# Phase 1 of the two-layer GNN kernel: edge comparisons and indexing moved ahead of the tile loop, with table clears and first loads reordered

A Trainium2 kernel in raw Bass, reviewed for correctness before it was run.

## The reference

~~~python
import numpy as np
import jax
import jax.numpy as jnp
def _softmax(x, axis=-1):
    return jax.nn.softmax(x, axis=axis)
def _gelu(x):
    return jax.nn.gelu(x, approximate=True)
def _silu(x):
    return jax.nn.silu(x)
def _sigmoid(x):
    return jax.nn.sigmoid(x)
def _layernorm(x, axis=-1, eps=1e-05):
    m = jnp.mean(x, axis=axis, keepdims=True)
    v = jnp.var(x, axis=axis, keepdims=True)
    return (x - m) / jnp.sqrt(v + eps)
def _scatter_add(tgt, idx, src, axis=0):
    return tgt.at[idx].add(src)
def _segment_sum(src, seg, n):
    return jax.ops.segment_sum(src, seg, n)
kernel_name = 'mk_gnn_preln_d2_gnn_r8_8e4a7e'
def setup_inputs(seed: int=0):
    np.random.seed(seed)
    _w = jnp.asarray
    def _rec_inputs():
        import jax
        import jax.numpy as jnp
        _gk = jax.random.key(seed)
        x = -0.0002117 + 1 * jax.random.normal(jax.random.fold_in(_gk, 1), (3125, 1024), jnp.float32)
        src = jax.random.randint(jax.random.fold_in(_gk, 2), (50000,), 0, 3125, jnp.int32)
        dst = jax.random.randint(jax.random.fold_in(_gk, 3), (50000,), 0, 3125, jnp.int32)
        _o = jnp.argsort(dst, stable=True)
        src = src[_o]
        dst = dst[_o]
        return (x, src, dst)
    x, src, dst = _rec_inputs()
    def _L0_gnn_setup():
        import jax, jax.numpy as jnp
        import numpy as np
        N = 3125
        E = 50000
        H = 4
        C = 256
        D_IN = 1024
        NEG_SLOPE = 0.2
        key = jax.random.key(seed)
        k1, k2, k3, k4, k5, k6 = jax.random.split(key, 6)
        x = jax.random.normal(k1, (N, D_IN), dtype=jnp.float32)
        edge_index = jax.random.randint(k2, (2, E), 0, N, dtype=jnp.int64)
        scale = 1.0 / np.sqrt(D_IN)
        W = jax.random.normal(k3, (D_IN, H * C), dtype=jnp.float32) * scale
        att_src = jax.random.normal(k4, (H, C), dtype=jnp.float32) * 0.1
        att_dst = jax.random.normal(k5, (H, C), dtype=jnp.float32) * 0.1
        bias = jax.random.normal(k6, (H * C,), dtype=jnp.float32) * 0.01
        return {'x': x, 'edge_index': edge_index, 'W': W, 'att_src': att_src, 'att_dst': att_dst, 'bias': bias}
    _L0_gnn_all = _L0_gnn_setup()
    _L0_gnn_in = {k: v for k, v in _L0_gnn_all.items() if k in ('W', 'att_src', 'att_dst', 'bias')}
    del _L0_gnn_all
    def _L1_gnn_setup():
        import jax, jax.numpy as jnp
        import numpy as np
        NEG_SLOPE = 0.1
        EPS = 1e-05
        key = jax.random.key(seed)
        k1, k2, k3, k4, k5 = jax.random.split(key, 5)
        N, E, DIN, DOUT = (1250, 20000, 1024, 1024)
        x = jax.random.normal(k1, (N, DIN), dtype=jnp.float32)
        W = jax.random.normal(k2, (DIN, DOUT), dtype=jnp.float32) * 0.02
        a = jax.random.normal(k3, (1, 2 * DOUT), dtype=jnp.float32) * 0.02
        src = jax.random.randint(k4, (E,), 0, N, dtype=jnp.int64)
        dst = jax.random.randint(k5, (E,), 0, N, dtype=jnp.int64)
        return {'x': x, 'W': W, 'a': a, 'src': src, 'dst': dst}
    _L1_gnn_all = _L1_gnn_setup()
    _L1_gnn_in = {k: v for k, v in _L1_gnn_all.items() if k in ('W', 'a')}
    del _L1_gnn_all
    return {'x': x, 'src': src, 'dst': dst, 'L0_gnn_W': _L0_gnn_in['W'], 'L0_gnn_att_src': _L0_gnn_in['att_src'], 'L0_gnn_att_dst': _L0_gnn_in['att_dst'], 'L0_gnn_bias': _L0_gnn_in['bias'], 'L1_gnn_W': _L1_gnn_in['W'], 'L1_gnn_a': _L1_gnn_in['a']}
def reference(x, src, dst, L0_gnn_W, L0_gnn_att_src, L0_gnn_att_dst, L0_gnn_bias, L1_gnn_W, L1_gnn_a):
    import jax
    import jax.numpy as jnp
    def _L0_gnn_ref(x, edge_index, W, att_src, att_dst, bias):
        import jax, jax.numpy as jnp
        import numpy as np
        N = 3125
        E = 50000
        H = 4
        C = 256
        D_IN = 1024
        NEG_SLOPE = 0.2
        xp = (x @ W).reshape(N, H, C)
        a_src = jnp.einsum('nhc,hc->nh', xp, att_src)
        a_dst = jnp.einsum('nhc,hc->nh', xp, att_dst)
        loops = jnp.arange(N, dtype=edge_index.dtype)
        src = jnp.concatenate([edge_index[0], loops])
        dst = jnp.concatenate([edge_index[1], loops])
        e = jax.nn.leaky_relu(a_src[src] + a_dst[dst], NEG_SLOPE)
        m = jax.ops.segment_max(e, dst, num_segments=N)
        ee = jnp.exp(e - m[dst])
        z = jax.ops.segment_sum(ee, dst, num_segments=N)
        alpha = ee / z[dst]
        msgs = xp[src] * alpha[:, :, None]
        out = jax.ops.segment_sum(msgs, dst, num_segments=N)
        out = out.reshape(N, H * C) + bias
        return jax.nn.relu(out)
    def _L1_gnn_ref(x, W, a, src, dst):
        import jax, jax.numpy as jnp
        import numpy as np
        NEG_SLOPE = 0.1
        EPS = 1e-05
        N = x.shape[0]
        d = W.shape[1]
        h = x @ W
        a_l, a_r = (a[0, :d], a[0, d:])
        al = h @ a_l
        ar = h @ a_r
        e = jnp.exp(-jax.nn.leaky_relu(al[src] + ar[dst], negative_slope=NEG_SLOPE))
        rowsum = jax.ops.segment_sum(e, src, num_segments=N)
        h_prime = jax.ops.segment_sum(e[:, None] * h[dst], src, num_segments=N)
        h_prime = h_prime / (rowsum[:, None] + EPS)
        return jax.nn.elu(h_prime)
    edge_index = jnp.stack([src, dst])
    h = jnp.maximum(_layernorm(x, axis=-1), 0.0)
    x = x + _L0_gnn_ref(h, edge_index, L0_gnn_W, L0_gnn_att_src, L0_gnn_att_dst, L0_gnn_bias)
    h = jnp.maximum(_layernorm(x, axis=-1), 0.0)
    x = x + _L1_gnn_ref(h, L1_gnn_W, L1_gnn_a, src, dst)
    return x
_drawn_inputs = setup_inputs
def setup_inputs(seed=0):
    import zlib
    import numpy as np
    out = dict(_drawn_inputs(seed))
    spreads = {}
    factors = {'L0_gnn_bias': 7.729, 'L1_gnn_a': 4.539}
    for name, (base, spread) in spreads.items():
        noise = np.random.default_rng([zlib.crc32(name.encode()), seed]).standard_normal(out[name].shape)
        drawn = base * np.exp(spread * noise) if base else spread * noise
        out[name] = jnp.asarray(drawn.astype(out[name].dtype))
    for name, factor in factors.items():
        out[name] = (out[name] * factor).astype(out[name].dtype)
    return out
~~~

## The kernel before

This version passed the check below.

Parts that the change does not touch are left out, as marked.

~~~python
from contextlib import ExitStack
import concourse.bass as bass
from concourse import mybir
F32 = mybir.dt.float32
BF16 = mybir.dt.bfloat16
F16 = mybir.dt.float16
U32 = mybir.dt.uint32
I32 = mybir.dt.int32
ALU = mybir.AluOpType
ACT = mybir.ActivationFunctionType
AX_X = mybir.AxisListType.X
P = 128
N = 3125
D = 1024
H = 4
C = D // H
E = 50000
SLOPE0 = 0.2
SLOPE1 = 0.1
LN_EPS = 1e-5
SUM_EPS = 1e-5
NEG = -1.0e30
TILES = -(-N // P)
NP = TILES * P
TAIL = N - (TILES - 1) * P
KC = D // P
HALF = 512
CX = C + 1
GT = 5
G = TILES // GT
GW = GT * P
EP = 125
ER = E // EP
HALO = 49
EX = HALO + ER + HALO
OOB = float(1 << 25)
EB = 20
EARLY = 4
CMP = (HALO - 1) // (2 * EARLY)
assert TILES == G * GT and EP * ER == E and ER % (2 * EB) == 0 and CMP * 2 * EARLY == HALO - 1 and CMP % 2 == 0
def rows(table, tile, size=P):
    return table[bass.ds(tile * P, size), :]
def hold(eng, passed, sem, value):
    eng.wait_ge(sem, value)
    eng.sem_inc(passed, 1)
def build(nc, x, src, dst, w0, att_src, att_dst, bias, w1, a1, out):
    counts = nc.dram_tensor("counts", [NP * NP, 1], F32, kind="Internal").ap()
    table = nc.dram_tensor("edge_table", [NP * NP, 1], F32, kind="Internal").ap()
    table2 = table.rearrange("(d s) o -> d (s o)", s=NP)
    arow_d = nc.dram_tensor("a_src_rows", [H * TILES, P], F32, kind="Internal").ap()
    trow_d = nc.dram_tensor("dst_term_rows", [G * 2 * H * GT, P], F32, kind="Internal").ap()
    agg_d = nc.dram_tensor("attention_sums", [H, NP, CX], F32, kind="Internal").ap()
    x1_d = nc.dram_tensor("x1", [NP, D], F32, kind="Internal").ap()
    alrow_d = nc.dram_tensor("al_rows", [TILES, P], F32, kind="Internal").ap()
    ctx = ExitStack()
    with ctx:
        ident = ctx.enter_context(nc.sbuf_tensor("ident", [P, P], F32))
        crowded = ctx.enter_context(nc.sbuf_tensor("crowded", [P, 1], I32))
        with ExitStack() as both:
            xp = both.enter_context(nc.sbuf_tensor("xp", [P, TILES, H, CX], F32))
            a_src = both.enter_context(nc.sbuf_tensor("a_src", [P, TILES * H], F32))
            a_dst = both.enter_context(nc.sbuf_tensor("a_dst", [P, TILES * H], F32))
            with ExitStack() as edges:
                key = edges.enter_context(nc.sbuf_tensor("key", [P, EX], F32))
                phase1(nc, x, src, dst, w0, att_src, att_dst, table, table2, arow_d,
                       ident, xp, a_src, a_dst, key, crowded)
                any_edges(nc, table, counts, ident, key, crowded)
            phase2(nc, table2, arow_d, trow_d, agg_d, ident, xp, a_src, a_dst)
        with ExitStack() as both:
            h2 = both.enter_context(nc.sbuf_tensor("h2", [P, TILES * D], F32))
            al = both.enter_context(nc.sbuf_tensor("al", [P, TILES], F32))
            ar = both.enter_context(nc.sbuf_tensor("ar", [P, TILES], F32))
            phase3(nc, x, bias, w1, a1, agg_d, x1_d, alrow_d, ident, h2, al, ar)
            phase4(nc, table2, alrow_d, x1_d, ident, h2, ar, out)
def phase1(nc, x, src, dst, w0, att_src, att_dst, table, table2, arow_d,
           ident, xp, a_src, a_dst, key, crowded):
    ctx = ExitStack()
    with ctx:
        def sb(name, shape, dt=F32):
            return ctx.enter_context(nc.sbuf_tensor(name, shape, dt))
        def sem(name):
            return ctx.enter_context(nc.semaphore(name))
        w_sb = sb("w0_sb", [P, KC, D])
        att_bc = sb("att_bc", [P, 2, D])
        xt = [sb(f"xt{k}", [P, D]) for k in range(2)]
        ht = [sb(f"ht{k}", [P, D]) for k in range(2)]
        hT = [sb(f"hT{k}", [P, KC, P]) for k in range(2)]
# ... lines 88 to 95 left out
        a_rows = sb("a_rows", [H * TILES, P])
        neg = sb("neg", [P, 1, GW])
        e_src = sb("e_src", [P, EX], I32)
        e_dst = sb("e_dst", [P, EX], I32)
        equal = [sb(f"equal{k}", [P, HALO + ER], BF16) for k in range(2)]
        later = sb("later", [P, ER], BF16)
        before = sb("before", [P, ER], BF16)
        back = sb("back", [P, 2, ER])
        bad = sb("bad", [P, 1])
        bad_all = sb("bad_all", [P, 1])
        lnc = sb("lnc", [P, ER])
        skip = sb("skip", [P, ER])
        idx = sb("idx", [P, ER], U32)
        idx_st = [sb(f"idx_st{k}", [P, EB], U32) for k in range(2)]
        lnc_st = [sb(f"lnc_st{k}", [P, EB]) for k in range(2)]
        eps = sb("eps", [P, 1])
        tp = ctx.enter_context(nc.psum_tensor("tp", [P, KC * P], F32))
        mm = [ctx.enter_context(nc.psum_tensor(f"mm{k}", [P, D], F32)) for k in range(2)]
        edges_in = sem("edges_in")
        weights_in = sem("weights_in")
        x_in = [sem(f"x_in{k}") for k in range(2)]
        neg_set = sem("neg_set")
        ones_set = sem("ones_set")
        table_clear = sem("table_clear")
        consts = sem("consts")
        stats_done = sem("stats_done")
# ... lines 122 to 124 left out
        norm_done = sem("norm_done")
        h_done = sem("h_done")
        h_used = sem("h_used")
        hT_done = sem("hT_done")
# ... lines 129 to 139 left out
        tallied = sem("tallied")
        edge_math = sem("edge_math")
        bad_set = sem("bad_set")
        bad_done = sem("bad_done")
        bad_summed = sem("bad_summed")
        ln_in = sem("ln_in")
        ln_done = sem("ln_done")
        idx_done = sem("idx_done")
        staged = sem("staged")
        lnc_out = [sem(f"lnc_out{k}") for k in range(2)]
        passed = sem("passed_phase1")
        block = ctx.enter_context(nc.Block())
        @block.sync
        def _(sp):
            sp.sem_inc(h_done, 2)
            sp.wait_ge(pads_set, 2)
            for e_sb, e_in in ((e_dst, dst), (e_src, src)):
                near = e_in.rearrange("(p t) -> p t", t=ER)
                sp.dma_start(e_sb[0:EP, HALO:HALO + ER], near).then_inc(edges_in, 16)
                sp.dma_start(e_sb[1:EP, 0:HALO], near[0:EP - 1, ER - HALO:ER]).then_inc(edges_in, 16)
                sp.dma_start(e_sb[0:EP - 1, HALO + ER:EX], near[1:EP, 0:HALO]).then_inc(edges_in, 16)
            sp.dma_start(w_sb[:, :, :], w0.rearrange("(k p) n -> p k n", p=P)).then_inc(weights_in, 16)
            for k, att in enumerate((att_src, att_dst)):
                sp.dma_start(att_bc[:, k, :],
                             att.rearrange("h c -> (h c)").rearrange("(o n) -> o n", o=1).to_broadcast([P, D]))\
                    .then_inc(weights_in, 16)
            def load(i, k, size=P):
                hold(sp, passed, h_done, i + 1)
                sp.dma_start(xt[k][0:size, :], rows(x, i, size)).then_inc(x_in[k], 16)
            with sp.Fori(0, TILES // 2) as r:
                i = r * 2
                for k in range(2):
                    load(i + k, k)
            load(TILES - 1, 0, TAIL)
            sp.wait_ge(a_rows_done, 1)
            sp.dma_start(arow_d, a_rows[:, :]).then_inc(a_rows_out, 16)
            sp.wait_ge(a_rows_out, 16)
        @block.gpsimd
        def _(pool):
            pool.memset(neg[:, :, :], NEG).then_inc(neg_set, 1)
            pool.memset(ident[:, :], 0.0).then_inc(consts, 1)
            pool.wait_ge(consts, 1)
            pool.affine_select(out=ident[:, :], in_=ident[:, :], compare_op=ALU.not_equal, fill=1.0,
                               base=0, pattern=[[-1, P]], channel_multiplier=1).then_inc(consts, 1)
            pool.wait_ge(bad_done, 1)
            pool.partition_all_reduce(bad_all[:, :], bad[:, :], P, bass.bass_isa.ReduceOp.add)\
                .then_inc(bad_summed, 1)
            pool.wait_ge(table_clear, 16 * TILES)
            pool.wait_ge(idx_done, 1)
            pool.wait_ge(ln_done, 2)
            def write_counts(b, k):
                cols = bass.ds(b * EB, EB)
                pool.tensor_copy(idx_st[k][:, :], idx[:, cols]).then_inc(staged, 1)
                pool.tensor_copy(lnc_st[k][:, :], lnc[:, cols]).then_inc(staged, 1)
                hold(pool, passed, staged, 2 * b + 2)
                for j in range(EB):
                    pool.indirect_dma_start(
                        out=table, out_offset=bass.IndirectOffsetOnAxis(ap=idx_st[k][:, j:j + 1], axis=0),
                        in_=lnc_st[k][:, j:j + 1], in_offset=None,
                        bounds_check=NP * NP - 1, oob_is_err=False).then_inc(lnc_out[k], 16)
            blocks = ER // EB
            for k in range(2):
                write_counts(k, k)
            with pool.Fori(1, blocks // 2) as r:
                b = r * 2
                for k in range(2):
                    hold(pool, passed, lnc_out[k], b * (8 * EB))
                    write_counts(b + k, k)
            for k in range(2):
                pool.wait_ge(lnc_out[k], ER * 8)
        @block.scalar
        def _(act):
            def normalise(i, k):
                act.wait_ge(aggr_done, i + 1)
                act.activation(std[:, :], mv[:, 1:2], ACT.Sqrt, bias=eps[:, :]).then_inc(std_done, 1)
                act.wait_ge(norm_done, i + 1)
                act.wait_ge(h_used, i + 1)
                act.activation(ht[k][:, :], xt[k][:, :], ACT.Relu, bias=nbias[:, :], scale=rstd[:, :])\
                    .then_inc(h_done, 1)
            def keep_transposed(i, k):
                act.wait_ge(h_used, i + 3)
                act.wait_ge(mm_done, i + 1)
                act.activation(hT[k][:, :, :].rearrange("p k n -> p (k n)"), tp[:, :], ACT.Copy)\
                    .then_inc(hT_done, 1)
            def keep_xp(i, k):
                act.wait_ge(scores_kept, 2 * i + 2)
                act.activation(xp[:, i, :, 0:C], mm[k][:, :].rearrange("p (h c) -> p h c", h=H), ACT.Copy)\
                    .then_inc(xp_copied, 1)
            act.sem_inc(h_used, 2)
            act.sem_inc(mm_done, 2)
            act.wait_ge(neg_set, 1)
            with act.Fori(0, TILES) as i:
                act.dma_start(rows(table2, i).rearrange("p (g w) -> p g w", w=GW),
                              neg[:, :, :].to_broadcast([P, G, GW])).then_inc(table_clear, 16)
            act.wait_ge(ones_set, 2)
            normalise(0, 0)
            normalise(1, 1)
            keep_transposed(0, 0)
            def pair(i):
                for k in range(2):
                    keep_transposed(i + k + 1, 1 - k)
                    normalise(i + k + 2, k)
                    keep_xp(i + k, k)
            with act.Fori(0, EARLY) as r:
                pair(r * 2)
            act.wait_ge(ln_in, 1)
            act.activation(lnc[:, :], lnc[:, :], ACT.Ln).then_inc(ln_done, 1)
            with act.Fori(EARLY, TILES // 2 - 1) as r:
                pair(r * 2)
            keep_transposed(TILES - 2, 1)
            normalise(TILES - 1, 0)
            keep_xp(TILES - 3, 0)
            keep_transposed(TILES - 1, 0)
            keep_xp(TILES - 2, 1)
            keep_xp(TILES - 1, 0)
            act.wait_ge(a_T_done, 1)
            act.activation(a_rows[:, :], tp[0:H * TILES, 0:P], ACT.Copy).then_inc(a_rows_done, 1)
        @block.vector
        def _(dve):
            dve.memset(e_dst[:, :], -1).then_inc(pads_set, 1)
            dve.memset(e_src[:, :], -1).then_inc(pads_set, 1)
            dve.memset(later[:, :], 0.0).then_inc(tallied, 1)
            dve.memset(before[:, :], 0.0).then_inc(tallied, 1)
            dve.memset(xp[:, :, :, C:CX], 1.0).then_inc(ones_set, 1)
            dve.memset(eps[:, :], LN_EPS).then_inc(ones_set, 1)
            def statistics(i, k, rounds):
                dve.wait_ge(x_in[k], rounds * 16)
                for j in range(2):
                    dve.bn_stats(stats[:, j, :], xt[k][:, j * HALF:(j + 1) * HALF]).then_inc(stats_done, 1)
                hold(dve, passed, stats_done, 2 * i + 2)
                dve.bn_aggr(mv[:, :], stats[:, :, :].rearrange("p a b -> p (a b)")).then_inc(aggr_done, 1)
                dve.wait_ge(std_done, i + 1)
                dve.reciprocal(rstd[:, :], std[:, :]).then_inc(rstd_done, 1)
                dve.wait_ge(rstd_done, i + 1)
                dve.scalar_tensor_tensor(out=nbias[:, :], in0=mv[:, 0:1], scalar=-1.0, in1=rstd[:, :],
                                         op0=ALU.mult, op1=ALU.mult).then_inc(norm_done, 1)
                dve.wait_ge(h_done, i + 3)
            def score(i, k):
                dve.wait_ge(mm_done, i + 3)
                for h in range(H):
                    for j in range(2):
                        dve.tensor_tensor_reduce(out=prod[:, :], in0=mm[k][:, h * C:(h + 1) * C],
                                                 in1=att_bc[:, j, h * C:(h + 1) * C], scale=1.0, scalar=0.0,
                                                 op0=ALU.mult, op1=ALU.add, accum_out=asd[k][:, j, h:h + 1])\
                            .then_inc(scored, 1)
                        dve.wait_ge(scored, i * (2 * H) + 2 * h + j + 1)
                dve.tensor_copy(a_src[:, bass.ds(i * H, H)], asd[k][:, 0, :]).then_inc(scores_kept, 1)
                dve.tensor_copy(a_dst[:, bass.ds(i * H, H)], asd[k][:, 1, :]).then_inc(scores_kept, 1)
            mine = slice(HALO, HALO + ER)
            def compare(k, slot):
                dve.tensor_tensor(equal[slot][:, :], key[:, 0:HALO + ER], key[:, bass.ds(k, HALO + ER)],
                                  ALU.is_equal).then_inc(compared, 1)
            def tally(k, slot):
                dve.wait_ge(compared, k)
                dve.wait_ge(tallied, k * 2)
                dve.tensor_tensor(later[:, :], later[:, :], equal[slot][:, mine], ALU.add).then_inc(tallied, 1)
                dve.tensor_tensor(before[:, :], before[:, :], equal[slot][:, bass.ds(k * -1 + HALO, ER)],
                                  ALU.add).then_inc(tallied, 1)
            def some_comparisons(k):
                for j in range(CMP):
                    dve.wait_ge(tallied, (k + j) * 2)
                    compare(k + j + 1, 1 - j % 2)
                    tally(k + j, j % 2)
            def index_edges():
                dve.tensor_tensor(back[:, 0, :], e_dst[:, mine], e_dst[:, HALO - 1:HALO + ER - 1],
                                  ALU.subtract).then_inc(edge_math, 1)
                dve.tensor_tensor(back[:, 1, :], e_dst[:, mine], e_dst[:, 0:ER],
                                  ALU.subtract).then_inc(edge_math, 1)
                dve.wait_ge(edge_math, 2)
                dve.tensor_scalar(back[:, 0, :], back[:, 0, :], 0.0, None, ALU.is_lt).then_inc(edge_math, 1)
                dve.tensor_scalar(back[:, 1, :], back[:, 1, :], 1.0, None, ALU.is_lt).then_inc(edge_math, 1)
                dve.wait_ge(edge_math, 4)
                dve.tensor_reduce(bad[0:EP, :], back[0:EP, :, :].rearrange("p a b -> p (a b)"), AX_X, ALU.max)\
                    .then_inc(bad_done, 1)
                dve.wait_ge(bad_done, 1)
                dve.wait_ge(tallied, 2 * HALO)
                dve.tensor_scalar(lnc[:, :], later[:, :], 1.0, None, ALU.add).then_inc(ln_in, 1)
                dve.tensor_scalar(back[:, 0, :], key[:, mine], 0.0, None, ALU.is_lt).then_inc(edge_math, 1)
                dve.wait_ge(edge_math, 5)
                dve.tensor_tensor(back[:, 0, :], back[:, 0, :], before[:, :], ALU.add).then_inc(edge_math, 1)
                dve.wait_ge(bad_summed, 1)
                dve.wait_ge(edge_math, 6)
                dve.tensor_scalar(back[:, 0, :], back[:, 0, :], bad_all[:, :], None, ALU.add)\
                    .then_inc(edge_math, 1)
                dve.tensor_copy(crowded[:, :], bad_all[:, :]).then_inc(edge_math, 1)
                dve.wait_ge(edge_math, 8)
                dve.tensor_scalar(skip[:, :], back[:, 0, :], 0.0, OOB, ALU.is_gt, ALU.mult)\
                    .then_inc(edge_math, 1)
                dve.wait_ge(edge_math, 9)
                dve.tensor_tensor(idx[:, :], skip[:, :], key[:, mine], ALU.add).then_inc(idx_done, 1)
                dve.wait_ge(ln_done, 1)
                dve.scalar_tensor_tensor(out=lnc[:, :], in0=later[:, :], scalar=0.5, in1=lnc[:, :],
                                         op0=ALU.is_gt, op1=ALU.mult).then_inc(ln_done, 1)
            dve.memset(bad[:, :], 0.0).then_inc(bad_set, 1)
            dve.wait_ge(bad_set, 1)
            dve.wait_ge(weights_in, 48)
            statistics(0, 0, 1)
            statistics(1, 1, 1)
            dve.wait_ge(edges_in, 96)
            dve.scalar_tensor_tensor(out=key[:, :], in0=e_dst[:, :], scalar=float(NP), in1=e_src[:, :],
                                     op0=ALU.mult, op1=ALU.add).then_inc(key_done, 1)
            dve.wait_ge(key_done, 1)
            compare(1, 0)
            with dve.Fori(0, EARLY) as r:
                for k in range(2):
                    statistics(r * 2 + k + 2, k, r + 2)
                    some_comparisons((r * 2 + k) * CMP + 1)
                    score(r * 2 + k, k)
            index_edges()
            with dve.Fori(EARLY, TILES // 2 - 1) as r:
                for k in range(2):
                    statistics(r * 2 + k + 2, k, r + 2)
                    score(r * 2 + k, k)
            statistics(TILES - 1, 0, TILES // 2 + 1)
            score(TILES - 3, 0)
            score(TILES - 2, 1)
            score(TILES - 1, 0)
            dve.wait_ge(scores_kept, 2 * TILES)
            dve.tensor_copy(a_hm[:, :].rearrange("p (h t) -> p h t", h=H),
                            a_src[:, :].rearrange("p (t h) -> p h t", h=H)).then_inc(a_hm_done, 1)
        @block.tensor
        def _(pe):
            def transpose_h(i, k):
                pe.wait_ge(h_done, i + 3)
                pe.wait_ge(hT_done, i)
                for c in range(KC):
                    last = pe.transpose(tp[:, c * P:(c + 1) * P], ht[k][:, c * P:(c + 1) * P], ident[:, :])
                last.then_inc(h_used, 1)
            def project(i, k):
                pe.wait_ge(hT_done, i + 1)
                pe.wait_ge(xp_copied, i + 1)
# ... lines 371 to 376 left out
            pe.wait_ge(consts, 2)
            pe.wait_ge(weights_in, 48)
            transpose_h(0, 0)
            with pe.Fori(0, TILES // 2) as r:
                i = r * 2
                for k in range(2):
# ... lines 383 to 388 left out
def any_edges(nc, table, counts, ident, key, crowded):
    with ExitStack() as ctx:
# ... lines 391 to 393 left out
        def sb(name, shape, dt=F32):
            return ctx.enter_context(nc.sbuf_tensor(name, shape, dt))
        def sem(name):
            return ctx.enter_context(nc.semaphore(name))
# ... lines 398 to 409 left out
        turned = ctx.enter_context(nc.psum_tensor("turned", [P, P], F32))
# ... lines 411 to 424 left out
        def _(sp):
            sp.wait_ge(set_up, 1)
            with sp.Fori(0, TILES) as i:
                sp.dma_start(rows(counts.rearrange("(d s) o -> d (s o)", s=NP), i), zeros[:, :])\
                    .then_inc(zeroed, 16)
        @block.gpsimd
        def _(pool):
# ... lines 432 to 437 left out
            pool.wait_ge(zeroed, 16 * TILES)
            with pool.Fori(0, ER) as c:
                pool.memset(seen[:, :], 0.0).then_inc(seen_clear, 1)
                hold(pool, passed, seen_clear, c + 1)
                hold(pool, passed, idx_ready, c + 1)
                pool.indirect_dma_start(out=seen[:, :], out_offset=None, in_=counts,
                                        in_offset=bass.IndirectOffsetOnAxis(ap=idx1[:, :], axis=0),
                                        bounds_check=NP * NP - 1, oob_is_err=False).then_inc(seen_in, 16)
                hold(pool, passed, ln_seen_done, c + 1)
                for to, value in ((counts, seen), (table, ln_seen)):
                    pool.indirect_dma_start(out=to, out_offset=bass.IndirectOffsetOnAxis(ap=idx1[:, :], axis=0),
                                            in_=value[:, :], in_offset=None,
                                            bounds_check=NP * NP - 1, oob_is_err=False).then_inc(written, 16)
                hold(pool, passed, written, (c + 1) * 32)
                pool.sem_inc(col_written, 1)
        @block.scalar
        def _(act):
            with act.Fori(0, ER) as c:
                act.wait_ge(seen_done, c + 1)
                act.activation(ln_seen[:, :], seen[:, :], ACT.Ln).then_inc(ln_seen_done, 1)
        @block.tensor
        def _(pe):
            with pe.Fori(0, ER) as c:
                pe.wait_ge(col_math, c * 7 + 2)
                pe.transpose(turned[:, :], spread[:, :], ident[:, :]).then_inc(turned_done, 1)
        @block.vector
        def _(dve):
            dve.wait_ge(set_up, 3)
            with dve.Fori(0, ER) as c:
                def step(n, ins):
                    ins.then_inc(col_math, 1)
                    dve.wait_ge(col_math, c * 7 + n)
                step(1, dve.tensor_copy(col[:, :], key[:, bass.ds(c + HALO, 1)]))
                step(2, dve.tensor_copy(spread[:, :], col[:, :].to_broadcast([P, P])))
                dve.wait_ge(turned_done, c + 1)
                step(3, dve.tensor_scalar(same[:, :], turned[:, :], col[:, :], None, ALU.is_equal))
# ... lines 474 to 483 left out
def phase2(nc, table2, arow_d, trow_d, agg_d, ident, xp, a_src, a_dst):
    CW = 400
    CH = NP // CW
    ITEMS = CH * GT
    STEPS = H * TILES
    VS = 4
    SPAN = 93
    FINISH, TURN, COPY = SPAN, SPAN + 1, SPAN + 2
    TM = 11
    assert CH * CW == NP and ITEMS % 2 == 0 and STEPS % VS == 0 and COPY < STEPS - 1
    due = {}
    for item in range(ITEMS):
# ... lines 496 to 498 left out
    with ctx:
        def sb(name, shape, dt=F32):
            return ctx.enter_context(nc.sbuf_tensor(name, shape, dt))
        def sem(name):
            return ctx.enter_context(nc.semaphore(name))
# ... lines 504 to 506 left out
        L = sb("L", [P, TILES, GW])
        t12 = [sb(f"t12_{k}", [P, 2, GW]) for k in range(2)]
        v = [sb(f"v{k}", [P, GW]) for k in range(VS)]
        blk = [sb(f"blk{k}", [P, GT, P]) for k in range(2)]
        bc = sb("bc", [P, H, CW])
# ... lines 512 to 522 left out
        acc = [ctx.enter_context(nc.psum_tensor(f"acc{k}", [P, HALF], F32)) for k in range(GT)]
        lt = ctx.enter_context(nc.psum_tensor("lt", [P, 2 * HALF], F32))
        spare = ctx.enter_context(nc.psum_tensor("spare", [P, HALF], F32))
# ... lines 526 to 549 left out
        def _(sp):
            def load_item(g, item):
                c, dt = divmod(item, GT)
                if dt == 0:
                    hold(sp, passed, maxed, (g * ITEMS + item) * H + H)
                    sp.dma_start(bc[:, :, :], arow_v[:, c * CW:(c + 1) * CW].rearrange("(o h) c -> o h c", o=1)
                                 .to_broadcast([P, H, CW])).then_inc(bc_in, 16)
                hold(sp, passed, maxed, (g * ITEMS + item) * H)
                sp.dma_start(nat[item % 2][:, :], table2[bass.ds(g * GW + dt * P, P), c * CW:(c + 1) * CW])\
                    .then_inc(nat_in[item % 2], 16)
            def store_sums(g, h):
                unit = g * H + h
                hold(sp, passed, acc_free, unit * GT + 2 * GT)
                sp.dma_start(agg_d[h, bass.ds(g * GW, GW), :].rearrange("(t p) c -> p t c", p=P),
                             stage[:, :, :]).then_inc(agg_out, 16)
            def group(g, ahead):
                for n in range(STEPS):
                    if ahead:
                        for item in due.get(n, ()):
                            load_item(g + 1, item)
                    if n % TILES == 8 and n > TILES:
                        store_sums(g, n // TILES - 1)
                store_sums(g, H - 1)
            sp.sem_inc(agg_out, 16)
            sp.sem_inc(maxed, H)
            for item in range(ITEMS):
                load_item(0, item)
            with sp.Fori(0, G - 1) as g:
                group(g, True)
            group(G - 1, False)
            sp.wait_ge(agg_out, 16 * G * H + 16)
        @block.gpsimd
        def _(pool):
            def load_block(g, s):
                hold(pool, passed, L_turned, g * TILES + s + 1)
                pool.dma_start(blk[s % 2][:, :, :],
                               table2[bass.ds(g * GW, GW), s * P:(s + 1) * P].rearrange("(t p) c -> p t c", p=P))\
                    .then_inc(blk_in[s % 2], 16)
            def load_terms(g, h, first=False):
                if not first:
                    hold(pool, passed, raw_done, g * STEPS + (h - 1) * TILES + 1)
                rows_g = trow_d[bass.ds(g * (2 * H * GT), 2 * H * GT), :]
                pool.dma_start(t12[h % 2][:, :, :],
                               rows_g.rearrange("(k h t) p -> h k (t p)", k=2, h=H)[h:h + 1, :, :]
                               .to_broadcast([P, 2, GW])).then_inc(t12_in[h % 2], 16)
            def store_terms(g):
                hold(pool, passed, t_copied, g + 1)
                pool.dma_start(trow_d[bass.ds(g * (2 * H * GT), 2 * H * GT), :], trow_t[:, :]).then_inc(t_out, 16)
                hold(pool, passed, t_out, g * 16 + 16)
            def prepare(g, first=False):
                for s in range(TILES):
# ... lines 601 to 604 left out
            prepare(0, first=True)
            with pool.Fori(0, G - 1) as g:
                for h in range(1, H):
                    load_terms(g, h)
# ... lines 609 to 612 left out
        def _(act):
# ... lines 614 to 618 left out
            def fill(g, s):
                act.wait_ge(L_turned, g * TILES + s + 3)
                act.activation(L[:, s, :], lt[:, 0:GW], ACT.Copy).then_inc(L_filled, 1)
            def copy_terms(g):
                act.wait_ge(t_turned, g + 1)
# ... lines 624 to 626 left out
            def group(g, ahead):
                for n in range(STEPS):
                    weigh(g, n)
                    if ahead and n >= STEPS - TILES + 2:
                        fill(g + 1, n - (STEPS - TILES + 2))
                    if ahead and n == COPY:
# ... lines 633 to 683 left out
        def _(dve):
# ... lines 685 to 697 left out
            def finish_terms(g):
# ... lines 699 to 718 left out
                for k, t in enumerate((t1, t2)):
                    then(dve.tensor_copy(trow[:, k, :, :], t[:, :].rearrange("p (t h) -> p h t", h=H)))
            def score(g, n):
                h, s = divmod(n, TILES)
                dve.wait_ge(v_used, g * STEPS + n + 1)
# ... lines 724 to 771 left out
def phase3(nc, x, bias, w1, a1, agg_d, x1_d, alrow_d, ident, h2, al, ar):
    ctx = ExitStack()
    with ctx:
        def sb(name, shape, dt=F32):
            return ctx.enter_context(nc.sbuf_tensor(name, shape, dt))
        def sem(name):
            return ctx.enter_context(nc.semaphore(name))
# ... lines 779 to 796 left out
        tp = ctx.enter_context(nc.psum_tensor("tp1", [P, KC * P], F32))
        mm = [ctx.enter_context(nc.psum_tensor(f"mmb{k}", [P, D], F32)) for k in range(2)]
# ... lines 799 to 823 left out
        def _(sp):
            def load(i, k, rounds, size=P):
                hold(sp, passed, h_done, i + 1)
                hold(sp, passed, x1_out[k], rounds * 16)
                sp.dma_start(xt[k][0:size, :], rows(x, i, size)).then_inc(x_in[k], 16)
                sp.dma_start(sums[k][:, :, :], agg_d[:, bass.ds(i * P, P), :].rearrange("h p c -> p h c"))\
                    .then_inc(x_in[k], 16)
            def store(i, k):
                hold(sp, passed, x1_done, i + 1)
                sp.dma_start(rows(x1_d, i), xt[k][:, :]).then_inc(x1_out[k], 16)
            sp.sem_inc(h_done, 2)
            load(0, 0, 0)
            sp.dma_start(bias_bc[:, :], bias.rearrange("(o n) -> o n", o=1).to_broadcast([P, D]))\
                .then_inc(weights_in, 16)
            sp.dma_start(a_bc[:, :, :].rearrange("p k n -> p (k n)"), a1.to_broadcast([P, 2 * D]))\
                .then_inc(weights_in, 16)
            sp.dma_start(w_sb[:, :, :], w1.rearrange("(k p) n -> p k n", p=P)).then_inc(weights_in, 16)
            load(1, 1, 0)
            with sp.Fori(0, TILES // 2 - 1) as r:
# ... lines 843 to 855 left out
        def _(act):
            def normalise(i, k):
# ... lines 858 to 861 left out
                act.activation(ht[k][:, :], xt[k][:, :], ACT.Relu, bias=nbias[:, :], scale=rstd[:, :])\
                    .then_inc(h_done, 1)
            def keep_transposed(i, k):
                act.wait_ge(h_used, i + 3)
# ... lines 866 to 892 left out
        def _(dve):
            def finish_layer(i, k, rounds):
                dve.wait_ge(x_in[k], rounds * 32)
                dve.wait_ge(y_done, i * H)
                dve.reciprocal(rz[:, :], sums[k][:, :, C:CX].rearrange("p h c -> p (h c)")).then_inc(rz_done, 1)
# ... lines 898 to 906 left out
                dve.wait_ge(x1_done, i + 1)
            def statistics(i, k):
                for j in range(2):
                    dve.bn_stats(stats[:, j, :], xt[k][:, j * HALF:(j + 1) * HALF]).then_inc(stats_done, 1)
                hold(dve, passed, stats_done, 2 * i + 2)
                dve.bn_aggr(mv[:, :], stats[:, :, :].rearrange("p a b -> p (a b)")).then_inc(aggr_done, 1)
# ... lines 913 to 915 left out
                dve.scalar_tensor_tensor(out=nbias[:, :], in0=mv[:, 0:1], scalar=-1.0, in1=rstd[:, :],
                                         op0=ALU.mult, op1=ALU.mult).then_inc(norm_done, 1)
                dve.wait_ge(h_done, i + 3)
            def score(i, k):
                dve.wait_ge(mm_done, i + 3)
                for j in range(2):
# ... lines 922 to 929 left out
            dve.memset(eps[:, :], LN_EPS).then_inc(eps_set, 1)
            dve.wait_ge(weights_in, 48)
            for k in range(2):
                finish_layer(k, k, 1)
# ... lines 934 to 945 left out
        def _(pe):
            def transpose_h(i, k):
                pe.wait_ge(h_done, i + 3)
                pe.wait_ge(hT_done, i)
                for c in range(KC):
# ... lines 951 to 960 left out
            pe.sem_inc(h2_copied, 2)
            pe.wait_ge(weights_in, 48)
            transpose_h(0, 0)
            with pe.Fori(0, TILES // 2) as r:
# ... lines 965 to 972 left out
def phase4(nc, table2, alrow_d, x1_d, ident, h2, ar, out):
    STEPS = 2 * TILES
    WS = 5
    KEEP, FINISH = 2, 4
    assert STEPS % WS == 0 and STEPS % 2 == 0
    ctx = ExitStack()
    with ctx:
        def sb(name, shape, dt=F32):
            return ctx.enter_context(nc.sbuf_tensor(name, shape, dt))
        def sem(name):
            return ctx.enter_context(nc.semaphore(name))
# ... lines 984 to 997 left out
        acc = [ctx.enter_context(nc.psum_tensor(f"accb{k}", [P, HALF], F32)) for k in range(GT)]
        rs_ps = ctx.enter_context(nc.psum_tensor("rs_ps", [P, HALF], F32))
# ... lines 1000 to 1020 left out
        def _(sp):
# ... lines 1022 to 1052 left out
            sp.dma_start(al_bc[:, :], alrow_d.rearrange("t p -> (t p)").rearrange("(o n) -> o n", o=1)
                         .to_broadcast([P, NP])).then_inc(al_in, 16)
            group(0, first=True)
            with sp.Fori(1, G - 1) as g:
# ... lines 1057 to 1083 left out
        def _(dve):
            def score(g, n):
                dt = n % TILES
                cols = bass.ds(g * GW, GW)
# ... lines 1088 to 1192 left out
_INS = ["x", "src", "dst", "L0_gnn_W", "L0_gnn_att_src", "L0_gnn_att_dst", "L0_gnn_bias",
        "L1_gnn_W", "L1_gnn_a"]
def kernel(**inputs):
# ... lines 1196 to 1201 left out
    for name in _INS:
        a = _np.ascontiguousarray(inputs[name])
        arrays[f"in_{name}_dram"] = a
        args.append(nc.dram_tensor(f"in_{name}_dram", a.shape, _mybir.dt.from_np(a.dtype), kind="ExternalInput").ap())
    out = nc.dram_tensor("out_0_dram", (N, D), _mybir.dt.float32, kind="ExternalOutput").ap()
# ... lines 1207 to 1210 left out
~~~

## The change

The change gets the edge list's duplicate counting finished before the layer-norm, projection and scoring loop, so the Pool engine can start its long run of indirect count writes early and overlap it with that loop. The first two x tiles load ahead of the weights. Half of the table clears are issued once those tiles have landed, and the other half after the first two normalisations. The 48 tallies run two per trip, with tiles 0 and 1 normalised after the first six trips, and the wait for the weights moves to just before scoring.

~~~diff
--- before.py
+++ after.py
@@ -34,11 +34,10 @@
 HALO = 49
 EX = HALO + ER + HALO
 OOB = float(1 << 25)
 EB = 20
-EARLY = 4
-CMP = (HALO - 1) // (2 * EARLY)
-assert TILES == G * GT and EP * ER == E and ER % (2 * EB) == 0 and CMP * 2 * EARLY == HALO - 1 and CMP % 2 == 0
+FIRST = 6
+assert TILES == G * GT and EP * ER == E and ER % (2 * EB) == 0 and HALO % 2 == 1
 def rows(table, tile, size=P):
     return table[bass.ds(tile * P, size), :]
 def hold(eng, passed, sem, value):
     eng.wait_ge(sem, value)
@@ -157,17 +156,19 @@
                 near = e_in.rearrange("(p t) -> p t", t=ER)
                 sp.dma_start(e_sb[0:EP, HALO:HALO + ER], near).then_inc(edges_in, 16)
                 sp.dma_start(e_sb[1:EP, 0:HALO], near[0:EP - 1, ER - HALO:ER]).then_inc(edges_in, 16)
                 sp.dma_start(e_sb[0:EP - 1, HALO + ER:EX], near[1:EP, 0:HALO]).then_inc(edges_in, 16)
+            def load(i, k, size=P):
+                hold(sp, passed, h_done, i + 1)
+                sp.dma_start(xt[k][0:size, :], rows(x, i, size)).then_inc(x_in[k], 16)
+            for k in range(2):
+                load(k, k)
             sp.dma_start(w_sb[:, :, :], w0.rearrange("(k p) n -> p k n", p=P)).then_inc(weights_in, 16)
             for k, att in enumerate((att_src, att_dst)):
                 sp.dma_start(att_bc[:, k, :],
                              att.rearrange("h c -> (h c)").rearrange("(o n) -> o n", o=1).to_broadcast([P, D]))\
                     .then_inc(weights_in, 16)
-            def load(i, k, size=P):
-                hold(sp, passed, h_done, i + 1)
-                sp.dma_start(xt[k][0:size, :], rows(x, i, size)).then_inc(x_in[k], 16)
-            with sp.Fori(0, TILES // 2) as r:
+            with sp.Fori(1, TILES // 2) as r:
                 i = r * 2
                 for k in range(2):
                     load(i + k, k)
             load(TILES - 1, 0, TAIL)
@@ -224,29 +225,32 @@
             def keep_xp(i, k):
                 act.wait_ge(scores_kept, 2 * i + 2)
                 act.activation(xp[:, i, :, 0:C], mm[k][:, :].rearrange("p (h c) -> p h c", h=H), ACT.Copy)\
                     .then_inc(xp_copied, 1)
+            def clear(i):
+                act.dma_start(rows(table2, i).rearrange("p (g w) -> p g w", w=GW),
+                              neg[:, :, :].to_broadcast([P, G, GW])).then_inc(table_clear, 16)
             act.sem_inc(h_used, 2)
             act.sem_inc(mm_done, 2)
             act.wait_ge(neg_set, 1)
-            with act.Fori(0, TILES) as i:
-                act.dma_start(rows(table2, i).rearrange("p (g w) -> p g w", w=GW),
-                              neg[:, :, :].to_broadcast([P, G, GW])).then_inc(table_clear, 16)
+            for k in range(2):
+                act.wait_ge(x_in[k], 16)
+            with act.Fori(0, TILES // 2) as i:
+                clear(i)
             act.wait_ge(ones_set, 2)
             normalise(0, 0)
             normalise(1, 1)
+            with act.Fori(TILES // 2, TILES) as i:
+                clear(i)
             keep_transposed(0, 0)
-            def pair(i):
+            act.wait_ge(ln_in, 1)
+            act.activation(lnc[:, :], lnc[:, :], ACT.Ln).then_inc(ln_done, 1)
+            with act.Fori(0, TILES // 2 - 1) as r:
+                i = r * 2
                 for k in range(2):
                     keep_transposed(i + k + 1, 1 - k)
                     normalise(i + k + 2, k)
                     keep_xp(i + k, k)
-            with act.Fori(0, EARLY) as r:
-                pair(r * 2)
-            act.wait_ge(ln_in, 1)
-            act.activation(lnc[:, :], lnc[:, :], ACT.Ln).then_inc(ln_done, 1)
-            with act.Fori(EARLY, TILES // 2 - 1) as r:
-                pair(r * 2)
             keep_transposed(TILES - 2, 1)
             normalise(TILES - 1, 0)
             keep_xp(TILES - 3, 0)
             keep_transposed(TILES - 1, 0)
@@ -294,13 +298,14 @@
                 dve.wait_ge(tallied, k * 2)
                 dve.tensor_tensor(later[:, :], later[:, :], equal[slot][:, mine], ALU.add).then_inc(tallied, 1)
                 dve.tensor_tensor(before[:, :], before[:, :], equal[slot][:, bass.ds(k * -1 + HALO, ER)],
                                   ALU.add).then_inc(tallied, 1)
-            def some_comparisons(k):
-                for j in range(CMP):
+            def two_comparisons(r):
+                k = r * 2 + 1
+                for j in range(2):
                     dve.wait_ge(tallied, (k + j) * 2)
-                    compare(k + j + 1, 1 - j % 2)
-                    tally(k + j, j % 2)
+                    compare(k + j + 1, 1 - j)
+                    tally(k + j, j)
             def index_edges():
                 dve.tensor_tensor(back[:, 0, :], e_dst[:, mine], e_dst[:, HALO - 1:HALO + ER - 1],
                                   ALU.subtract).then_inc(edge_math, 1)
                 dve.tensor_tensor(back[:, 1, :], e_dst[:, mine], e_dst[:, 0:ER],
@@ -331,23 +336,22 @@
                 dve.scalar_tensor_tensor(out=lnc[:, :], in0=later[:, :], scalar=0.5, in1=lnc[:, :],
                                          op0=ALU.is_gt, op1=ALU.mult).then_inc(ln_done, 1)
             dve.memset(bad[:, :], 0.0).then_inc(bad_set, 1)
             dve.wait_ge(bad_set, 1)
-            dve.wait_ge(weights_in, 48)
-            statistics(0, 0, 1)
-            statistics(1, 1, 1)
             dve.wait_ge(edges_in, 96)
             dve.scalar_tensor_tensor(out=key[:, :], in0=e_dst[:, :], scalar=float(NP), in1=e_src[:, :],
                                      op0=ALU.mult, op1=ALU.add).then_inc(key_done, 1)
             dve.wait_ge(key_done, 1)
             compare(1, 0)
-            with dve.Fori(0, EARLY) as r:
-                for k in range(2):
-                    statistics(r * 2 + k + 2, k, r + 2)
-                    some_comparisons((r * 2 + k) * CMP + 1)
-                    score(r * 2 + k, k)
+            with dve.Fori(0, FIRST) as r:
+                two_comparisons(r)
+            statistics(0, 0, 1)
+            statistics(1, 1, 1)
+            with dve.Fori(FIRST, HALO // 2) as r:
+                two_comparisons(r)
             index_edges()
-            with dve.Fori(EARLY, TILES // 2 - 1) as r:
+            dve.wait_ge(weights_in, 48)
+            with dve.Fori(0, TILES // 2 - 1) as r:
                 for k in range(2):
                     statistics(r * 2 + k + 2, k, r + 2)
                     score(r * 2 + k, k)
             statistics(TILES - 1, 0, TILES // 2 + 1)
~~~

## The check

The check is the build for the chip, then a run in the instruction-level simulator with its race detector on. The run must end, and the outputs must be finite and agree with the reference within bounds. The ways it can end:

A. it passes
B. a data race: two accesses to the same memory (SBUF, PSUM or DRAM) that nothing orders, a PSUM bank conflict among them
C. a semaphore race: a wait that different increments can meet, or an increment or clear that is not ordered with a wait and can change what the wait sees
D. deadlock or hang: instructions wait on each other for ever, whether the build finds the cycle, the simulator stops, or the run times out
E. NaN or inf turns up in an output or on the way
F. wrong values: finite, but they differ from the reference by more than the check allows
G. a read of memory that was never written or still holds another tile's data, or an access out of bounds
H. the build refuses the kernel: no space, an operand or instruction that the hardware rules do not allow, or a check of the builder such as low-precision accumulation
I. the chip stops the program with an error

## The review, before the run

**Constants.** TILES = 25, G = GT = 5, HALO = 49, ER = 400, EX = 498. The new assert `HALO % 2 == 1` holds. In the shown code, `EARLY` and `CMP` were used only in the lines replaced.

**Comparison counts.** `two_comparisons(r)` with k = 2r+1 and r = 0..23 tallies 1..48 and compares 2..49, after `compare(1, 0)`.
- `tallied` starts at 2 from the two memsets and gains 2 per tally, ending at 98. `index_edges` waits for `2 * HALO` = 98.
- Odd comparisons use slot 0 and even ones slot 1, in both `compare` and `tally`.
- `compare(k + j + 1, 1 - j)` overwrites the slot read by tally k+j-1. The wait `tallied >= (k + j) * 2` is met only after both adds of that tally.
- The read-after-write on `equal` is covered by `dve.wait_ge(compared, k)`, and the in-place adds by `dve.wait_ge(tallied, k * 2)`.
- The largest key slice is 49..497 of 498. The `equal` slice starts between 48 and 1. Both are in bounds.

**x loads and `x_in`.** `load(0)` and `load(1)` wait for `h_done` 1 and 2, which `sp.sem_inc(h_done, 2)` meets. The loop now covers tiles 2..23, then the tail, so every tile loads once.
- The new ACT waits `act.wait_ge(x_in[k], 16)` can be met only by the first load on each semaphore.
- Load 2 needs `h_done >= 3` and load 3 needs 4. Those come from normalise 0 and 1, which follow the ACT waits in program order, so no later increment can meet them.

**Table clears.** Ranges 0..11 and 12..24 give 25 DMAs and 400 counts. Pool's `pool.wait_ge(table_clear, 16 * TILES)` still needs every one before the first scatter. `neg` is set before either loop and never rewritten.

**Weights.** DVE reads `att_bc` only in `score`, which follows the moved `dve.wait_ge(weights_in, 48)`. PE has its own wait for 48. Statistics and comparisons do not touch the weights.

**Deadlock: the place deserving the least trust.** ACT now blocks on `ln_in` before its main loop, and DVE blocks on `ln_done` before its own.
- DVE runs 6 trips, then statistics 0 and 1. These need ACT's square root and Relu. ACT gets there after the x waits, 12 clear issues and `ones_set`, none of which depends on later DVE work.
- ACT then issues 13 clears and `keep_transposed(0, 0)`, which needs `h_used >= 3`. PE supplies it from `h_done >= 3`, `consts` and `weights_in`. `mm_done >= 1` is met by ACT's own increment of 2.
- ACT waits for `ln_in`. DVE supplies it after the remaining 18 trips, waiting only on itself.
- DVE's `bad_summed` wait needs Pool, which waits only for `bad_done` at that point. `table_clear` comes later in Pool's stream.
- ACT runs Ln, `ln_done` becomes 1, DVE makes it 2 and goes on.
- PE may transpose tile 1 and project tile 0 meanwhile, then stops at `h_done >= 5` until the main loops start. No cycle closes.

**Main loops.** ACT and DVE both run r = 0..10 with the same bodies and epilogues as before, minus the comparisons. Normalises 2..23 match statistics 2..23, with tile 24 in the epilogue.
- Reuse of `mv`, `std`, `rstd` and `nbias` is still closed by `dve.wait_ge(h_done, i + 3)`.
- `asd[k]` does not rely on the removed comparisons. `score(i+2)` needs `mm_done`, whose project waits for `xp_copied`, and that copy waits for `scores_kept`.
- PSUM: ACT reads `mm[k]` only after `scores_kept`, and PE rewrites it only after `xp_copied`. `tp` alternates through `h_used` and `hT_done`. Both are unchanged.

**Edge buffers.** Pads are memset before the DMAs (`pads_set`), and `edges_in` 96 covers all six loads before `key` is formed. `lnc` goes DVE, ACT, DVE, Pool through `ln_in`, `ln_done` 1 and `ln_done` 2.

**Build and numerics.** There are no new tiles, operand types or arithmetic. Keys stay near 1e7, below 2^24. The register expressions match the earlier form, and no new register-valued wait stands in front of a DMA or `bn_aggr` without `hold`.

Chances: A 92%, B 2%, C 1.5%, D 2%, E 0.3%, F 0.7%, G 0.4%, H 1%, I 0.1%.

Forecast: A

## The result

The version passed the check.

## Which parts matter

Each of these was run through the same check:

- the change without its part at lines 161 to 169 (from `sp.dma_start(w_sb[:, :, :], w0.rearrange("(k p) n -> p k n", p=P)).the`) of the kernel before: passed the check
- the change without its part at lines 237 to 238 (from `keep_transposed(0, 0)`) of the kernel before: deadlocked ("DeadlockException: Deadlock detected! / simulate(): machine quiescent with 6 timeline(s) still parked — deadlock: /   core 0 I-118: parked on SemWait { wait: SyncWait { sync_type: semaphore, id: 106, ant_name: Some("table_clear"), wait_mode: sem_ge_imm, wait_value: Some(400), wait_reg: None }, receive_overhead_ns: 8 }")

## Why

**The ACT/DVE handshake.** This is the riskiest place, because each engine now stops for the other before its main loop.

- DVE order: six trips of `two_comparisons`, `statistics(0, 0, 1)`, `statistics(1, 1, 1)`, eighteen trips, `index_edges()`, main loop.
- ACT order: x waits, twelve clears, `normalise(0, 0)`, `normalise(1, 1)`, thirteen clears, `keep_transposed(0, 0)`, `act.wait_ge(ln_in, 1)`, Ln, main loop.

DVE's early waits on ACT (`std_done`, and `h_done` 3 and 4) are met by the two normalises, which stand before ACT's `ln_in` wait. DVE raises `ln_in` inside `index_edges()` before its own `dve.wait_ge(ln_done, 1)`. ACT's `keep_transposed(0, 0)` needs `h_used` 3, which PE gives after transposing tile 0. No wait points back.

A small slip would close a cycle (not run). Suppose `index_edges()` stood behind the first `statistics` of the main loop. That call, for tile 2, would wait for `std_done` 3. ACT's `normalise` for tile 2 stands behind its `ln_in` wait, and `ln_in` would now come after the stuck `statistics`.

**The split table clear.** Pool waits at `pool.wait_ge(table_clear, 16 * TILES)`, which is 400. The loops `act.Fori(0, TILES // 2)` and `act.Fori(TILES // 2, TILES)` issue 12 and 13 clears, so 192 + 208 = 400.

The run without the part at lines 237 to 238 deadlocked with a timeline parked on `table_clear` at 400. By its line range, that variant loses the second clear loop. The new Ln and main-loop header go with it, and `def pair(i):` returns with no caller.

Twelve clears then give 192, and no later instruction raises the semaphore. For that Pool wait, the failure is a shortfall of increments, not a cycle. ACT's `keep_transposed(TILES - 2, 1)` would also need `h_used` 26, out of reach without the loop.

**The x loads.** The first two loads need `h_done` 1 and 2, which SP's own `sp.sem_inc(h_done, 2)` meets. ACT's new `x_in` waits therefore depend on nothing that ACT does later.

The run without the part at lines 161 to 169 puts these loads behind the weights again, and it passed. Their early place is not needed for the result.

**Comparisons.** Trips 0..23 tally 1..48, so `tallied` ends at 2 + 96 = 98, which is `2 * HALO`. Each `equal` slot is rewritten only after the `tallied` wait that covers its last reader. If the second loop ended one trip short, `tallied` would stop at 94 and DVE would park in `index_edges()` (not run).

**The moved weights wait.** `att_bc` is first read in `score`, after `dve.wait_ge(weights_in, 48)`. `score` also waits for `mm_done` 3 or more, which follows PE's own wait for the weights. The moved wait is thus probably a second guard; dropping it was not run.

**Not settled.** The deadlocked variant lost several things at once, and the printed message names one of six parked timelines. It proves the missing clears fatal, but does not test the Ln position alone. No run shows whether the new order is faster.

## On a chip

The code orders the changed accesses by semaphores, and `table_clear` is read only at its full total of 400, which the skill page on DMA requires before data counts as landed. A pass says nothing of speed: that page says DMAs issued from SP and ACT run on the same 16 engines and interleave, so whether holding back the clears helps the x loads is open. Nothing shown ran on a chip.

## The review in hindsight

The forecast was right. The deciding step was the deadlock section, which walked ACT and DVE in program order and found that DVE's statistics for tiles 0 and 1 are served before ACT stops at `ln_in`. It also showed that Pool reaches its `table_clear` wait only after supplying `bad_summed`.

The count in "Ranges 0..11 and 12..24 give 25 DMAs and 400 counts" is the one a run bore out. With the second clear loop gone, a timeline parked on exactly that value.

The x-load section argued that SP's own increment of `h_done` meets the `h_done` waits of its first two loads. That also helps explain why the run with those loads back behind the weights passed, although the review did not separate the loads' position, which passed either way, from the counts the result needs.

No real flaw in the reasoning shows up.

## What to carry to other kernels

When a loop that feeds a counted semaphore is split, add up the increments of both halves against the waiter's total: a missing half of the clears parked a timeline on `table_clear` at 400. When work moves ahead of a shared loop, write each engine's waits in program order and check that no wait's supplier stands behind a wait that itself needs the waiter's later work. Separate the moves the result needs from those that only shift timing; here the early x loads could be undone and the check still passed.
